# A change to a kernel

A Trainium2 kernel in raw Bass. Each change is traced through the code before it is run; then its result is given, and at the end why.

## The inputs

The reference program's inputs, by name, type and shape:

~~~text
L0_attn_a_x: float32 [2, 1024, 128]
L0_attn_a_w_attn: float32 [128, 384]
L0_attn_a_w_proj: float32 [128, 128]
L0_attn_a_lambda_q1: float32 [4]
L0_attn_a_lambda_q2: float32 [4]
L0_attn_a_lambda_k1: float32 [4]
L0_attn_a_lambda_k2: float32 [4]
L0_attn_a_gamma: float32 [8]
L0_attn_b_Wq: float32 [128, 1024]
L0_attn_b_bq: float32 [1024]
L0_attn_b_Wk: float32 [128, 1024]
L0_attn_b_bk: float32 [1024]
L0_attn_b_Wv: float32 [128, 1024]
L0_attn_b_bv: float32 [1024]
L0_attn_b_Wo: float32 [1024, 128]
L0_attn_b_bo: float32 [128]
L0_ffn_W: float32 [128, 128]
L0_ffn_Wp: float32 [32, 128]
L0_ffn_bp: float32 [32]
L0_ffn_sim: float32 [32, 4]
L0_ffn_temp: float32 [1]
L0_ffn_Wd0: float32 [1, 128]
L0_ffn_Wu0: float32 [128, 1]
L0_ffn_Wd1: float32 [2, 128]
L0_ffn_Wu1: float32 [128, 2]
L0_ffn_Wd2: float32 [4, 128]
L0_ffn_Wu2: float32 [128, 4]
L0_ffn_Wd3: float32 [8, 128]
L0_ffn_Wu3: float32 [128, 8]
~~~

## The kernel

This version passes the check below. Parts that the changes do not touch are left out, as marked.

~~~python
from contextlib import ExitStack
import concourse.bass as bass
from concourse import mybir
F32 = mybir.dt.float32
BF16 = mybir.dt.bfloat16
ALU = mybir.AluOpType
ACT = mybir.ActivationFunctionType
X = mybir.AxisListType.X
P = 128
D = 128
BATCH = 2
T = 1024
NT = T // P
TILES = BATCH * NT
EPS = 1e-5
NEG = -1e30
BIG = 3e38
LAMBDA_INIT = 0.2
A_HD = 4
A_V = 8
GROUPS = 8
# ... lines 22 to 25 left out
C = 64
HID = H * C
JB = 2
CHUNKS = C // JB
# ... lines 30 to 42 left out
PROJ = 32
E = 4
R_PAD = 8
CLAMP_MAX = 4.605170185988092
FT = 4
class Count:
    def __init__(self, sem, per, first=0):
        self.sem, self.per, self.first, self.n = sem, per, first, 0
    def at(self, it, k):
        return it * self.per + (self.first + k)
    def next(self, it):
        self.n += 1
        return self.at(it, self.n)
    def check(self):
        assert self.n == self.per, (self.sem, self.n, self.per)
def phase_a1(nc, x_all, w, ident, rows_q, rows_k, v_nat, pw):
    S = TILES // FT
    with ExitStack() as ctx:
        sb = lambda n, s, d=F32: ctx.enter_context(nc.sbuf_tensor("a1_" + n, s, d))
        sem = lambda n, per: Count(ctx.enter_context(nc.semaphore("a1_" + n)), per)
# ... lines 63 to 67 left out
        ps_t = ctx.enter_context(nc.psum_tensor("a1_ps_t", [P, FT * P], F32))
        ps = ctx.enter_context(nc.psum_tensor("a1_ps", [P, 3, FT * P], F32))
        dve_step = sem("dve_step", 19)
# ... lines 71 to 74 left out
        block = ctx.enter_context(nc.Block())
        @block.vector
        def _(dve):
            with dve.Fori(0, S) as s:
                layernorm(nc, dve, dve_step, x_all[:, bass.ds(s * FT, FT), :], xn, sq, st, rstd_ready, s)
                for i, rows in enumerate((rows_q, rows_k)):
                    dve.wait_ge(qkv_psum.sem, qkv_psum.at(s, i + 1))
                    nc.vector.tensor_scalar(res[:], ps[:, i, :], 1.0 / A_HD if i == 0 else 1.0, None, ALU.mult).then_inc(dve_step.sem, 1)
                    dve.wait_ge(dve_step.sem, dve_step.next(s))
                    for part in range(3):
                        dst = rows[:, part, bass.ds(s * FT * P, FT * P)]
                        nc.vector.tensor_copy(dst, res[:]).then_inc(dve_step.sem, 1)
                        dve.wait_ge(dve_step.sem, dve_step.next(s))
                        if part < 2:
                            nc.vector.tensor_tensor(res[:], res[:], dst, ALU.subtract).then_inc(dve_step.sem, 1)
                            dve.wait_ge(dve_step.sem, dve_step.next(s))
                dve.wait_ge(qkv_psum.sem, qkv_psum.at(s, 3))
                nc.vector.tensor_copy(v_nat[:, bass.ds(s * FT, FT), :], ps[:, 2, :].rearrange("p (n d) -> p n d", n=FT)).then_inc(dve_step.sem, 1)
                dve.wait_ge(dve_step.sem, dve_step.next(s))
            dve_step.check()
        @block.gpsimd
        def _(pool):
            with pool.Fori(0, S) as s:
                pool.wait_ge(dve_step.sem, dve_step.at(s, 5))
                nc.gpsimd.tensor_tensor(st[:, 3, :], st[:, 2, :], pw[:, 0:FT], ALU.pow).then_inc(rstd_ready.sem, 1)
        @block.scalar
        def _(act):
            with act.Fori(0, S) as s:
                act.wait_ge(xnT_psum.sem, xnT_psum.at(s, 1))
                nc.scalar.copy(xnT[:], ps_t[:]).then_inc(xnT_ready.sem, 1)
        @block.tensor
        def _(pe):
            with pe.Fori(0, S) as s:
                pe.wait_ge(dve_step.sem, dve_step.at(s, 6))
                for n in range(FT):
                    last = nc.tensor.transpose(ps_t[:, n * P:(n + 1) * P], xn[:, n, :], ident[:])
                last.then_inc(xnT_psum.sem, 1)
                pe.wait_ge(xnT_ready.sem, xnT_ready.at(s, 1))
                for i in range(2):
                    nc.tensor.matmul(ps[:, i, :], w[:, i * D:(i + 1) * D], xnT[:], start=True, stop=True).then_inc(qkv_psum.sem, 1)
                for n in range(FT):
                    last = nc.tensor.matmul(ps[:, 2, n * P:(n + 1) * P], xnT[:, n * P:(n + 1) * P], w[:, 2 * D:3 * D],
                                            start=True, stop=True)
                last.then_inc(qkv_psum.sem, 1)
def layernorm(nc, dve, dve_step, x, xn, sq, st, rstd_ready, s):
    n = xn.shape[1]
    bc = lambda i: st[:, i, :].unsqueeze(2).broadcast_to([P, n, D])
    nc.vector.tensor_reduce(st[:, 0, :], x, X, ALU.add).then_inc(dve_step.sem, 1)
    dve.wait_ge(dve_step.sem, dve_step.next(s))
    nc.vector.scalar_tensor_tensor(xn[:], bc(0), -1.0 / D, x, ALU.mult, ALU.add).then_inc(dve_step.sem, 1)
    dve.wait_ge(dve_step.sem, dve_step.next(s))
    nc.vector.tensor_tensor(sq[:], xn[:], xn[:], ALU.mult).then_inc(dve_step.sem, 1)
    dve.wait_ge(dve_step.sem, dve_step.next(s))
    nc.vector.tensor_reduce(st[:, 1, :], sq[:], X, ALU.add).then_inc(dve_step.sem, 1)
    dve.wait_ge(dve_step.sem, dve_step.next(s))
    nc.vector.tensor_scalar(st[:, 2, :], st[:, 1, :], 1.0 / D, EPS, ALU.mult, ALU.add).then_inc(dve_step.sem, 1)
    dve.wait_ge(dve_step.sem, dve_step.next(s))
    dve.wait_ge(rstd_ready.sem, rstd_ready.at(s, 1))
# ... lines 133 to 177 stand in the diff
                if part < 2:
                    nc.gpsimd.tensor_tensor(k["bias"][:], k["bias"][:], bias_parts[:, part, :],
                                            ALU.subtract).then_inc(bias_step.sem, 1)
                    pool.wait_ge(bias_step.sem, bias_step.next(0))
        @block.sync
        def _(sp):
            sp.wait_ge(bias_step.sem, 5)
            for part in range(3):
                sp.dma_start(k["bias3"][part:part + 1].rearrange("p i c -> p (i c)"), bias_parts[:, part, :]).then_inc(bias_moved, 16)
# ... lines 187 to 321 stand in the diff
    with ExitStack() as ctx:
        sb = lambda n, s, d=F32: ctx.enter_context(nc.sbuf_tensor("a3_" + n, s, d))
        sem = lambda n, per: Count(ctx.enter_context(nc.semaphore("a3_" + n)), per)
        sq = sb("sq", [P, FT * HV, A_V])
        ms = sb("ms", [P, 3, FT * HV])
        nrm = sb("nrm", [P, FT * HV, A_V])
        nT = sb("nT", [P, FT * P])
        ps_t = ctx.enter_context(nc.psum_tensor("a3_ps_t", [P, FT * P], F32))
        ps_o = ctx.enter_context(nc.psum_tensor("a3_ps_o", [P, FT, D], F32))
        dve_step = sem("dve_step", 6)
        rms_ready = sem("rms_ready", 1)
        nT_psum = sem("nT_psum", 1)
        nT_ready = sem("nT_ready", 1)
        o_psum = sem("o_psum", 1)
        block = ctx.enter_context(nc.Block())
        @block.vector
        def _(dve):
            with dve.Fori(0, S) as s:
                a = att[:, bass.ds(s * FT, FT), :].rearrange("p n (h c) -> p (n h) c", c=A_V)
                nc.vector.tensor_tensor(sq[:], a, a, ALU.mult).then_inc(dve_step.sem, 1)
                dve.wait_ge(dve_step.sem, dve_step.next(s))
                nc.vector.tensor_reduce(ms[:, 0, :], sq[:], X, ALU.add).then_inc(dve_step.sem, 1)
                dve.wait_ge(dve_step.sem, dve_step.next(s))
                nc.vector.tensor_scalar(ms[:, 1, :], ms[:, 0, :], 1.0 / A_V, EPS, ALU.mult, ALU.add).then_inc(dve_step.sem, 1)
                dve.wait_ge(dve_step.sem, dve_step.next(s))
                dve.wait_ge(rms_ready.sem, rms_ready.at(s, 1))
                nc.vector.tensor_tensor(nrm[:], a, ms[:, 2, :].unsqueeze(2).broadcast_to([P, FT * HV, A_V]), ALU.mult).then_inc(dve_step.sem, 1)
                dve.wait_ge(dve_step.sem, dve_step.next(s))
                nc.vector.tensor_tensor(nrm[:], nrm[:], gamma8[:].unsqueeze(1).broadcast_to([P, FT * HV, A_V]), ALU.mult).then_inc(dve_step.sem, 1)
                dve.wait_ge(dve_step.sem, dve_step.next(s))
                dve.wait_ge(o_psum.sem, o_psum.at(s, 1))
                xs = x_all[:, bass.ds(s * FT, FT), :]
                nc.vector.tensor_tensor(xs, ps_o[:], xs, ALU.add).then_inc(dve_step.sem, 1)
                dve.wait_ge(dve_step.sem, dve_step.next(s))
            dve_step.check()
        @block.gpsimd
        def _(pool):
            with pool.Fori(0, S) as s:
                pool.wait_ge(dve_step.sem, dve_step.at(s, 3))
                nc.gpsimd.tensor_tensor(ms[:, 2, :], ms[:, 1, :], pw[:, 0:FT * HV], ALU.pow).then_inc(rms_ready.sem, 1)
        @block.scalar
        def _(act):
            with act.Fori(0, S) as s:
                act.wait_ge(nT_psum.sem, nT_psum.at(s, 1))
                nc.scalar.copy(nT[:], ps_t[:]).then_inc(nT_ready.sem, 1)
        @block.tensor
        def _(pe):
            with pe.Fori(0, S) as s:
                pe.wait_ge(dve_step.sem, dve_step.at(s, 5))
                for n in range(FT):
                    last = nc.tensor.transpose(ps_t[:, n * P:(n + 1) * P],
                                               nrm[:, n * HV:(n + 1) * HV, :].rearrange("p h c -> p (h c)"), ident[:])
                last.then_inc(nT_psum.sem, 1)
                pe.wait_ge(nT_ready.sem, nT_ready.at(s, 1))
                for n in range(FT):
                    last = nc.tensor.matmul(ps_o[:, n, :], nT[:, n * P:(n + 1) * P], w_proj[:], start=True, stop=True)
                last.then_inc(o_psum.sem, 1)
def phase_f(nc, tag, x_all, k, out_dram):
    S = TILES // FT
    with ExitStack() as ctx:
        sb = lambda n, s, d=F32: ctx.enter_context(nc.sbuf_tensor(f"{tag}_{n}", s, d))
        sem = lambda n, per: Count(ctx.enter_context(nc.semaphore(f"{tag}_{n}")), per)
# ... lines 384 to 393 left out
        psum = lambda n, s: ctx.enter_context(nc.psum_tensor(f"{tag}_{n}", s, F32))
# ... lines 395 to 399 left out
        ps_o = psum("ps_o", [P, FT, D])
        dve_step = sem("dve_step", 25)
# ... lines 402 to 406 left out
        exp_done = sem("exp_done", 1)
# ... lines 408 to 410 left out
        stored = ctx.enter_context(nc.semaphore(f"{tag}_stored"))
        block = ctx.enter_context(nc.Block())
        @block.vector
        def _(dve):
            with dve.Fori(0, S) as s:
                xs = x_all[:, bass.ds(s * FT, FT), :]
                row = lambda i: r1[:, i, :]
                bc = lambda i: r1[:, i, :].unsqueeze(2).broadcast_to([P, FT, E])
                layernorm(nc, dve, dve_step, xs, xn, sq, st, rstd_ready, s)
                dve.wait_ge(p_psum.sem, p_psum.at(s, 1))
                nc.vector.tensor_scalar(pr[:, 0, :], ps_p[:], k["bp"][:], None, ALU.add).then_inc(dve_step.sem, 1)
                dve.wait_ge(dve_step.sem, dve_step.next(s))
                nc.vector.tensor_tensor(pr[:, 1, :], pr[:, 0, :], pr[:, 0, :], ALU.mult).then_inc(dve_step.sem, 1)
# ... lines 424 to 430 left out
                nc.vector.reciprocal(row(1), row(0)).then_inc(dve_step.sem, 1)
                dve.wait_ge(dve_step.sem, dve_step.next(s))
                nc.vector.tensor_tensor(g[:, 0], lg[:, :, 0:E], bc(1), ALU.mult).then_inc(dve_step.sem, 1)
                dve.wait_ge(dve_step.sem, dve_step.next(s))
                nc.vector.tensor_reduce(row(2), g[:, 0], X, ALU.max).then_inc(dve_step.sem, 1)
                dve.wait_ge(dve_step.sem, dve_step.next(s))
                nc.vector.tensor_tensor(g[:, 1], g[:, 0], bc(2), ALU.subtract).then_inc(dve_step.sem, 1)
                dve.wait_ge(dve_step.sem, dve_step.next(s))
                dve.wait_ge(exp_done.sem, exp_done.at(s, 1))
                nc.vector.tensor_reduce(row(3), g[:, 2], X, ALU.add).then_inc(dve_step.sem, 1)
                dve.wait_ge(dve_step.sem, dve_step.next(s))
                nc.vector.reciprocal(row(4), row(3)).then_inc(dve_step.sem, 1)
                dve.wait_ge(dve_step.sem, dve_step.next(s))
                nc.vector.tensor_tensor(g[:, 3], g[:, 2], bc(4), ALU.mult).then_inc(dve_step.sem, 1)
                dve.wait_ge(dve_step.sem, dve_step.next(s))
                nc.vector.tensor_reduce(row(5), g[:, 3], X, ALU.max).then_inc(dve_step.sem, 1)
# ... lines 447 to 449 left out
                nc.vector.tensor_tensor(g[:, 5], g[:, 4], k["rank4"][:].unsqueeze(1).broadcast_to([P, FT, E]), ALU.mult).then_inc(dve_step.sem, 1)
                dve.wait_ge(dve_step.sem, dve_step.next(s))
                nc.vector.tensor_reduce(row(6), g[:, 5], X, ALU.max).then_inc(dve_step.sem, 1)
# ... lines 453 to 455 left out
                nc.vector.tensor_tensor(g[:, 5], g[:, 4], g[:, 3], ALU.mult).then_inc(dve_step.sem, 1)
                dve.wait_ge(dve_step.sem, dve_step.next(s))
                nc.vector.tensor_tensor(down[:].rearrange("p n e r -> p (n e) r"),
                                        ps_d[:].rearrange("p n (e r) -> p (n e) r", e=E),
                                        g[:, 5].rearrange("p n e -> p (n e)").unsqueeze(2)
                                        .broadcast_to([P, FT * E, R_PAD]), ALU.mult).then_inc(dve_step.sem, 1)
                dve.wait_ge(dve_step.sem, dve_step.next(s))
                dve.wait_ge(o_psum.sem, o_psum.at(s, 1))
                nc.vector.tensor_tensor(xs, ps_o[:], xs, ALU.add).then_inc(dve_step.sem, 1)
                dve.wait_ge(dve_step.sem, dve_step.next(s))
            dve_step.check()
        @block.gpsimd
        def _(pool):
            with pool.Fori(0, S) as s:
# ... lines 470 to 474 left out
        def _(act):
            with act.Fori(0, S) as s:
                act.wait_ge(xnT_psum.sem, xnT_psum.at(s, 1))
                nc.scalar.copy(xnT[:], ps_t[:]).then_inc(xnT_ready.sem, 1)
                act.wait_ge(dve_step.sem, dve_step.at(s, 14))
                nc.scalar.activation(g[:, 2], g[:, 1], ACT.Exp).then_inc(exp_done.sem, 1)
                act.wait_ge(dT_psum.sem, dT_psum.at(s, 1))
                nc.scalar.copy(downT[:], ps_dT[:]).then_inc(dT_ready.sem, 1)
        @block.tensor
        def _(pe):
            with pe.Fori(0, S) as s:
                tile = lambda n: slice(n * P, (n + 1) * P)
                pe.wait_ge(dve_step.sem, dve_step.at(s, 6))
                for n in range(FT):
                    last = nc.tensor.transpose(ps_t[:, tile(n)], xn[:, n, :], k["ident"][:])
# ... lines 490 to 500 left out
                for n in range(FT):
                    last = nc.tensor.transpose(ps_dT[:, tile(n)], down[:, n].rearrange("p e r -> p (e r)"), k["ident"][:])
                last.then_inc(dT_psum.sem, 1)
                pe.wait_ge(dT_ready.sem, dT_ready.at(s, 1))
                for n in range(FT):
                    nc.tensor.matmul(ps_o[:, n, :], xnT[:, tile(n)], k["wT"][:], start=True, stop=False)
                    last = nc.tensor.matmul(ps_o[:, n, :], downT[:, tile(n)], k["wu"][:], start=False, stop=True)
                last.then_inc(o_psum.sem, 1)
        if out_dram is not None:
            @block.sync
            def _(sp):
# ... lines 512 to 515 left out
def phase_b(nc, x_all, k):
    with ExitStack() as ctx:
        sb = lambda n, s, d=F32: ctx.enter_context(nc.sbuf_tensor("b_" + n, s, d))
        sem = lambda n, per: Count(ctx.enter_context(nc.semaphore("b_" + n)), per)
# ... lines 520 to 533 left out
        acc = ctx.enter_context(nc.psum_tensor("b_acc", [P, 4, H, C // 2], F32))
        stage = ctx.enter_context(nc.psum_tensor("b_stage", [P, 4, 512], F32))
# ... lines 536 to 547 left out
        exp_done = sem("exp_done", CHUNKS)
# ... lines 549 to 555 left out
        block = ctx.enter_context(nc.Block())
        DH = H - POOL_HEADS
        def all_tiles(eng, tile):
            tile(0, 0, True, False)
            with eng.Fori(0, (TILES - 2) // 2) as u:
# ... lines 561 to 568 left out
        def keys(t, buf, at, h=slice(0, H)):
            c = ORDER[at]
            n = C - JB * c
            return t[:, buf, h, JB * c:JB * c + JB].unsqueeze(3).broadcast_to([P, t[:, buf, h].shape[1], JB, n])
        def queries(t, buf, at):
            c = ORDER[at]
            n = C - JB * c
            return t[:, buf, :, JB * c:C].unsqueeze(2).broadcast_to([P, H, JB, n])
        def flat(t, buf):
            return t[:, buf].rearrange("p h c -> p (h c)")
        def folds_until(at):
            return sum((c in FOLD_EV) + (c in FOLD_P) for c in ORDER[:at + 1])
# ... lines 581 to 585 left out
        def _(dve):
            def multiply(it, buf, c, first):
                if c >= P_RING or not first:
                    dve.wait_ge(summed.sem, summed.at(it, c - P_RING + 1))
                pc = chunk(p_ring, c)
                nc.vector.tensor_tensor(pc, queries(q, buf, c), keys(key, buf, c), ALU.mult).then_inc(product.sem, 1)
                dve.wait_ge(product.sem, product.at(it, 2 * c + 1))
                corner = pc[:, :, :, 0:JB]
                nc.vector.tensor_tensor(corner, corner, k["corner"][:].unsqueeze(1).broadcast_to([P, H, JB, JB]),
                                        ALU.min).then_inc(product.sem, 1)
            def fold(it, c):
# ... lines 597 to 599 left out
                for ring, which in ((ev_ring, FOLD_EV), (p_ring, FOLD_P)):
                    if ORDER[c] in which:
                        t = chunk(ring, c)
                        nc.vector.tensor_tensor(t[:, :, 0], t[:, :, 0], t[:, :, 1], ALU.add).then_inc(folded.sem, 1)
            def norm(it):
                xn_step.n = 0
                layernorm(nc, dve, xn_step, x_all[:, bass.ds(it, 1), :], xn, sq, st, rstd_ready, it)
            def maxima(it, buf, part):
                if part == 0:
                    dve.wait_ge(qkv_taken.sem, qkv_taken.at(it, 2))
                    nc.vector.tensor_tensor_scan(flat(m, buf), k["reset_max"][:], flat(key, buf), 0.0,
                                                 ALU.min, ALU.max).then_inc(m_step.sem, 1)
                elif part == 1:
                    nc.vector.tensor_tensor_scan(kmin[:].rearrange("p h c -> p (h c)"), k["reset_min"][:], flat(key, buf), 0.0,
                                                 ALU.max, ALU.min).then_inc(m_step.sem, 1)
                else:
                    dve.wait_ge(m_step.sem, m_step.at(it, 2))
                    nc.vector.tensor_tensor(m[:, buf], m[:, buf], q[:, buf], ALU.mult).then_inc(m_step.sem, 1)
                    nc.vector.tensor_tensor(kmin[:], kmin[:], q[:, buf], ALU.mult).then_inc(m_step.sem, 1)
# ... lines 619 to 621 left out
            def divide(it):
                dve.wait_ge(sums_taken.sem, sums_taken.at(it, 2))
                nc.vector.reciprocal(sums[:, 1], sums[:, 1]).then_inc(divided.sem, 1)
                dve.wait_ge(divided.sem, divided.at(it, 1))
                nc.vector.tensor_tensor(sums[:, 0], sums[:, 0], sums[:, 1], ALU.mult).then_inc(divided.sem, 1)
            def residual(it):
                dve.wait_ge(o_psum.sem, o_psum.at(it, 1))
                nc.vector.tensor_tensor(osum[:, 0, :], stage[:, 2, 0:D], k["bo"][:], ALU.add).then_inc(x_step.sem, 1)
                dve.wait_ge(x_step.sem, x_step.at(it, 1))
                xs = x_all[:, bass.ds(it, 1), :]
                nc.vector.tensor_tensor(xs, xs, osum[:], ALU.add).then_inc(x_step.sem, 1)
            def tile(it, buf, first, last):
                for c in range(CHUNKS):
                    coming = ahead_of(it, buf, last, c, MULTIPLY_AHEAD)
                    if coming:
                        multiply(*coming, first and c + MULTIPLY_AHEAD < CHUNKS)
# ... lines 638 to 640 left out
                    dve.wait_ge(exp_done.sem, exp_done.at(it, c + 1))
                    if c >= EV_RING or not first:
                        dve.wait_ge(summed.sem, summed.at(it, c - EV_RING + 1))
                    nc.vector.tensor_tensor(ev[:, 0:DH], pc[:, 0:DH], keys(val, buf, c, slice(0, DH)),
                                            ALU.mult).then_inc(ev_dve.sem, 1)
                    if c > 0:
                        fold(it, c - 1)
                    if not first and c == DIVIDE_AT:
                        divide(it - 1)
                    if not first and c == RESIDUAL_AT:
# ... lines 651 to 659 left out
            for part in range(3):
                maxima(0, 0, part)
# ... lines 662 to 667 left out
        def _(pool):
# ... lines 669 to 671 left out
            def shift(it, buf, c):
                pool.wait_ge(product.sem, product.at(it, 2 * c + 2))
                pc = chunk(p_ring, c)
                nc.gpsimd.tensor_tensor(pc, pc, queries(m, buf, c), ALU.subtract).then_inc(shifted.sem, 1)
            def tile(it, buf, first, last):
                for c in range(CHUNKS):
# ... lines 678 to 680 left out
                    pool.wait_ge(exp_done.sem, exp_done.at(it, c + 1))
                    if c >= EV_RING or not first:
                        pool.wait_ge(summed.sem, summed.at(it, c - EV_RING + 1))
                    pc, ev = chunk(p_ring, c), chunk(ev_ring, c)
                    nc.gpsimd.tensor_tensor(ev[:, DH:H], pc[:, DH:H], keys(val, buf, c, slice(DH, H)),
                                            ALU.mult).then_inc(ev_pool.sem, 1)
# ... lines 687 to 693 left out
        def _(act):
            def copy_xnT(it):
                act.wait_ge(xnT_psum.sem, xnT_psum.at(it, 1))
                nc.scalar.copy(xnT[:], stage[:, 0, 0:P]).then_inc(xnT_ready.sem, 1)
            def take(it, buf, i):
                act.wait_ge(qkv_psum.sem, qkv_psum.at(it, i + 1))
                src = stage[:, 2 * (i % 2):2 * (i % 2) + 2, :].rearrange("p a b -> p (a b)")
                nc.scalar.activation(flat((q, key, val)[i], buf), src, ACT.Copy,
                                     scale=0.125 if i == 0 else 1.0).then_inc(qkv_taken.sem, 1)
            def copy_oT(it):
                act.wait_ge(oT_psum.sem, oT_psum.at(it, 1))
                nc.scalar.copy(oT[:], stage[:, 0:2, :].rearrange("p a b -> p (a b)")).then_inc(oT_ready.sem, 1)
            def tile(it, buf, first, last):
                for c in range(CHUNKS):
                    act.wait_ge(shifted.sem, shifted.at(it, c + 1))
                    pc = chunk_flat(p_ring, c)
                    nc.scalar.activation(pc, pc, ACT.Exp).then_inc(exp_done.sem, 1)
                    if not first and c == COPY_O_AT:
# ... lines 712 to 717 left out
                for w in range(2):
                    nc.scalar.copy(sums[:, w].rearrange("p h (a i) -> p a h i", a=2),
# ... lines 720 to 726 left out
        def _(pe):
            def turn_xn(it):
                pe.wait_ge(xn_step.sem, xn_step.at(it, 6))
                nc.tensor.transpose(stage[:, 0, 0:P], xn[:, 0, :], k["ident"][:]).then_inc(xnT_psum.sem, 1)
            def qkv(it, i):
# ... lines 732 to 734 left out
                for half in range(2):
                    last = nc.tensor.matmul(stage[:, 2 * (i % 2) + half, :], xnT[:],
                                            k["wqkv"][:, i, half * 512:(half + 1) * 512], start=True, stop=False)
                    last = nc.tensor.matmul(stage[:, 2 * (i % 2) + half, :], k["ones3"][:],
                                            k["bias3"][:, i, half * 512:(half + 1) * 512], start=False, stop=True)
                last.then_inc(qkv_psum.sem, 1)
            def turn_o(it):
                pe.wait_ge(divided.sem, divided.at(it, 2))
                of = sums[:, 0].rearrange("p h c -> p (h c)")
                for i in range(HID // P):
                    last = nc.tensor.transpose(stage[:, i // 4, i % 4 * P:(i % 4 + 1) * P], of[:, i * P:(i + 1) * P],
                                               k["ident"][:])
# ... lines 747 to 753 left out
            def tile(it, buf, first, last_tile):
                for c in range(CHUNKS):
                    if c == 0 and not first:
# ... lines 757 to 762 left out
                    for w, (ring, which) in enumerate(((ev_ring, FOLD_EV), (p_ring, FOLD_P))):
                        src = chunk(ring, c)
                        last_j = 0 if ORDER[c] in which else JB - 1
                        for half in range(2):
                            lo, hi = max(j0, half * 32), half * 32 + 32
                            if lo >= hi:
                                continue
                            closes = all(max(JB * d, half * 32) >= hi for d in ORDER[c + 1:])
                            for j in range(last_j + 1):
                                last = nc.tensor.matmul(acc[:, 2 * w + half, :, lo - 32 * half:], k["ident"][:],
                                                        src[:, :, j, lo - j0:hi - j0],
                                                        start=c == 0 and j == 0, stop=closes and j == last_j)
                    last.then_inc(summed.sem, 1)
                    if not first and c == TURN_O_AT:
                        turn_o(it - 1)
                    if not first and c == PROJECT_AT:
# ... lines 779 to 791 left out
def build(nc, a, out):
    with ExitStack() as ctx, ExitStack() as ctx_a:
        sb = lambda n, s, d=F32: ctx.enter_context(nc.sbuf_tensor(n, s, d))
        sb_a = lambda n, s, d=F32: ctx_a.enter_context(nc.sbuf_tensor(n, s, d))
        x_all = sb("x_all", [P, TILES, D])
        k = {}
        for name, shape, dt in (
            ("ident", [P, P], F32), ("wT", [P, D], F32), ("wpT", [P, PROJ], F32), ("wdT", [P, E * R_PAD], F32),
# ... lines 800 to 805 left out
        for name, shape in (("pw", [P, 64]), ("ph", [P, 64]), ("ones32", [PROJ, PROJ]), ("simn", [PROJ, E]), ("lam", [P, 1]),
                            ("gamma8", [P, A_V]), ("tmp", [P, 4, A_HD])):
# ... lines 808 to 811 left out
        for name, shape, dt in (
            ("w_attn", [P, 3 * D], F32), ("w_proj", [P, D], F32), ("ident_b", [P, P], BF16), ("mask", [P, P], BF16),
            ("mask_t", [P, P], BF16), ("sel_q", [P, 3, GROUPS * P], BF16), ("sel_k", [P, 3, GROUPS * P], BF16),
            ("one_rows", [P, 1], F32), ("bias", [1, 3 * HID], F32), ("lams", [P, 4, A_HD], F32), ("gamma", [P, A_V], F32),
# ... lines 816 to 818 left out
        loaded = ctx.enter_context(nc.semaphore("loaded"))
        filled = ctx.enter_context(nc.semaphore("filled"))
        dve_step = Count(ctx.enter_context(nc.semaphore("k_dve_step")), 0)
        act_step = Count(ctx.enter_context(nc.semaphore("k_act_step")), 0)
        pool_step = Count(ctx.enter_context(nc.semaphore("k_pool_step")), 0)
        norm_psum = ctx.enter_context(nc.semaphore("norm_psum"))
        with ExitStack() as ctx2:
            ps = ctx2.enter_context(nc.psum_tensor("k_ps", [PROJ, E], F32))
            block = ctx2.enter_context(nc.Block())
            n_loads = 16 * (len(loads) + 1)
            @block.sync
            def _(sp):
# ... lines 831 to 834 left out
            def _(act):
# ... lines 836 to 838 left out
                nc.scalar.activation(k["lams"][:, 0, 0:2], k["lams"][:, 2, 0:2], ACT.Exp).then_inc(act_step.sem, 1)
                act.wait_ge(dve_step.sem, dve_step.at(0, 3))
                nc.scalar.activation(t32[:, 4, 1:2], t32[:, 4, 0:1], ACT.Exp).then_inc(act_step.sem, 1)
            @block.gpsimd
            def _(pool):
# ... lines 844 to 851 left out
            def _(pe):
                pe.wait_ge(filled, 4)
                pe.wait_ge(dve_step.sem, dve_step.at(0, 4))
                nc.tensor.matmul(ps[:], k["ones32"][:], t32[:, 0, :], start=True, stop=True).then_inc(norm_psum, 1)
            @block.vector
            def _(dve):
                dve.wait_ge(loaded, n_loads)
                lams = k["lams"]
                nc.vector.tensor_tensor(k["tmp"][:, 0:2, :], lams[:, 0:4:2, :], lams[:, 1:4:2, :], ALU.mult).then_inc(dve_step.sem, 1)
                dve.wait_ge(dve_step.sem, dve_step.next(0))
                nc.vector.tensor_reduce(lams[:, 2, 0:2], k["tmp"][:, 0:2, :], X, ALU.add).then_inc(dve_step.sem, 1)
# ... lines 863 to 865 left out
                nc.vector.tensor_tensor(t32[:, 0, :], k["sim"][:], k["sim"][:], ALU.mult).then_inc(dve_step.sem, 1)
                dve.wait_ge(dve_step.sem, dve_step.next(0))
                dve.wait_ge(norm_psum, 1)
                nc.vector.tensor_copy(t32[:, 1, :], ps[:]).then_inc(dve_step.sem, 1)
# ... lines 870 to 873 left out
                nc.vector.reciprocal(t32[:, 5, :], t32[:, 3, :]).then_inc(dve_step.sem, 1)
                dve.wait_ge(dve_step.sem, dve_step.next(0))
                nc.vector.tensor_tensor(t32[:, 0, :], k["sim"][:], t32[:, 5, :], ALU.mult).then_inc(dve_step.sem, 1)
                dve.wait_ge(dve_step.sem, dve_step.next(0))
                dve.wait_ge(act_step.sem, act_step.at(0, 2))
                nc.vector.tensor_scalar(k["simn"][:], t32[:, 0, :], t32[:, 4, 1:2], None, ALU.mult).then_inc(dve_step.sem, 1)
                dve.wait_ge(dve_step.sem, dve_step.next(0))
                nc.vector.tensor_tensor(k["tmp"][:, 3, 0:1], lams[:, 0, 0:1], lams[:, 0, 1:2], ALU.subtract).then_inc(dve_step.sem, 1)
                dve.wait_ge(dve_step.sem, dve_step.next(0))
                nc.vector.tensor_scalar(k["lam"][:], k["tmp"][:, 3, 0:1], LAMBDA_INIT, None, ALU.add).then_inc(dve_step.sem, 1)
                dve.wait_ge(dve_step.sem, dve_step.next(0))
                nc.vector.tensor_scalar(k["gamma8"][:], k["gamma"][:], 1.0 - LAMBDA_INIT, None, ALU.mult).then_inc(dve_step.sem, 1)
                dve.wait_ge(dve_step.sem, dve_step.next(0))
        rows_q = sb_a("rows_q", [P, 3, BATCH * T], BF16)
        rows_k = sb_a("rows_k", [P, 3, BATCH * T], BF16)
        v_nat = sb_a("v_nat", [P, TILES, D])
        att = sb_a("att", [P, TILES, D])
        phase_a1(nc, x_all, k["w_attn"], k["ident"], rows_q, rows_k, v_nat, k["pw"])
# ... lines 892 to 897 left out
def kernel(**inputs):
# ... lines 899 to 905 left out
    rows = lambda v, n=P: np.ascontiguousarray(np.broadcast_to(v, (n,) + v.shape))
# ... lines 907 to 930 left out
    for name, terms in (("sel_q", TERM_Q), ("sel_k", TERM_K)):
        sel = np.zeros((P, 3, GROUPS, 4, 32), np.float32)
# ... lines 933 to 946 left out
    first = (np.arange(HID) % C == 0)
# ... lines 948 to 960 left out
~~~

## The check

Each version is built for the chip and then run in the instruction-level simulator with its race detector on. The run must end, and the outputs must be finite and agree with the reference within bounds. A version can fail by a data race, a semaphore race, a deadlock, NaN or inf, wrong values, a read of memory that it has not written, or a refusal by the build. The simulator fills memory that was never written with NaN and refuses most reads of bytes that still belong to an earlier tile.

## Change 1, to the kernel above

~~~diff
--- before.py
+++ after.py
@@ -133,45 +133,64 @@
     nc.vector.tensor_tensor(xn[:], xn[:], bc(3), ALU.mult).then_inc(dve_step.sem, 1)
     dve.wait_ge(dve_step.sem, dve_step.next(s))
 def phase_a2(nc, rows_q, rows_k, v_nat, att, k):
+    JOBS = BATCH * GROUPS
     with ExitStack() as ctx:
         sb = lambda n, s, d=F32: ctx.enter_context(nc.sbuf_tensor("a2_" + n, s, d))
         sem = lambda n, per, first=0: Count(ctx.enter_context(nc.semaphore("a2_" + n)), per, first)
-        rq = sb("rq", [P, T], BF16)
-        rk = sb("rk", [P, T], BF16)
-        v1 = sb("v1", [P, NT, 2, 32])
+        rq = sb("rq", [P, 2, T], BF16)
+        rk = sb("rk", [P, 2, T], BF16)
+        v1 = sb("v1", [P, 2, NT, 2, 32])
+        half_max = sb("half_max", [P, 2, NT, 4])
         negm = sb("negm", [P, NT, 4])
         mrows = sb("mrows", [P, NT, P], BF16)
         ex = sb("ex", [P, 4, T])
         o_sb = sb("o_sb", [P, T])
         rd = sb("rd", [P, NT, 4])
         oh = sb("oh", [P, NT, 4, A_V])
-        ps = ctx.enter_context(nc.psum_tensor("a2_ps", [P, 8, 512], F32))
-        ready = sem("ready", 2)
         bias_parts = sb("bias_parts", [1, 3, 3 * HID], BF16)
+        ps_st = ctx.enter_context(nc.psum_tensor("a2_ps_st", [P, 2, 2, 512], F32))
+        ps_o = ctx.enter_context(nc.psum_tensor("a2_ps_o", [P, 2, 512], F32))
+        ps_f = ctx.enter_context(nc.psum_tensor("a2_ps_f", [P, 2, 512], F32))
+        ready = sem("ready", 3)
         bias_step = sem("bias_step", 5)
         bias_moved = ctx.enter_context(nc.semaphore("a2_bias_moved"))
-        dve_step = sem("dve_step", 12, 1)
+        units = [(t, hh, piece) for t in range(NT) for piece in range(t // 4 + 1) for hh in range(4)]
+        steps = [(sbk, hh) for sbk in range(NT) for hh in range(4)]
+        max_step = sem("max_step", 6)
         rows_psum = sem("rows_psum", 3)
         rows_sb = sem("rows_sb", 3)
-        units = [(t, (0, 1, 2, 3)) for t in range(4)] + [(t, hh) for t in range(4, NT) for hh in ((0, 1), (2, 3))]
         sc_psum = sem("sc_psum", len(units))
         max_done = sem("max_done", len(units))
-        steps = [(sbk, hh) for sbk in range(NT) for hh in range(4)]
+        v1_ready = sem("v1_ready", 1)
         st_psum = sem("st_psum", len(steps))
         exp_done = sem("exp_done", len(steps))
         av_done = sem("av_done", len(steps), 1)
         o_copied = sem("o_copied", 1)
         oT_psum = sem("oT_psum", 1)
-        v1_ready = sem("v1_ready", 1)
+        out_step = sem("out_step", 7, 1)
         block = ctx.enter_context(nc.Block())
-        def base(u):
-            return 4 * (u % 2)
+        LAG = 3
+        ROWS_AT, KEYS_AT, UNITS_FROM = 2, 4, 6
+        def units_after(n):
+            if n < UNITS_FROM:
+                return 0
+            width = [NT - sbk for sbk, _ in steps]
+            return len(units) * sum(width[UNITS_FROM:n + 1]) // sum(width[UNITS_FROM:])
+        def all_jobs(eng, first_half, both, second_half):
+            first_half(0, 0, 0)
+            with eng.Fori(0, GROUPS - 1) as g:
+                both(g, 0, 2 * g, g, 1, 2 * g + 1)
+                both(g, 1, 2 * g + 1, g + 1, 0, 2 * g + 2)
+            both(GROUPS - 1, 0, JOBS - 2, GROUPS - 1, 1, JOBS - 1)
+            second_half(GROUPS - 1, 1, JOBS - 1)
         @block.gpsimd
         def _(pool):
             nc.gpsimd.memset(mrows[:], 0.0).then_inc(ready.sem, 1)
-            nc.gpsimd.memset(v1[:, :, :, A_V + 1:], 0.0)
-            nc.gpsimd.memset(v1[:, :, :, 0:A_V], 0.0)
-            nc.gpsimd.memset(v1[:, :, :, A_V:A_V + 1], 1.0).then_inc(ready.sem, 1)
+            nc.gpsimd.memset(half_max[:], BIG).then_inc(ready.sem, 1)
+            for b in range(2):
+                nc.gpsimd.memset(v1[:, b, :, :, A_V + 1:], 0.0)
+                last = nc.gpsimd.memset(v1[:, b, :, :, A_V:A_V + 1], 1.0)
+            last.then_inc(ready.sem, 1)
             for part in range(3):
                 nc.gpsimd.tensor_copy(bias_parts[:, part, :], k["bias"][:]).then_inc(bias_step.sem, 1)
                 pool.wait_ge(bias_step.sem, bias_step.next(0))
@@ -187,135 +206,183 @@
             sp.wait_ge(bias_moved, 48)
         @block.tensor
         def _(pe):
-            pe.wait_ge(ready.sem, 2)
+            pe.wait_ge(ready.sem, 3)
             pe.sem_inc(av_done.sem, 1)
-            with pe.Fori(0, BATCH) as b, pe.Fori(0, GROUPS) as g:
-                it = b * GROUPS + g
-                def spread(sel, rows, bank, stop):
-                    for half in range(2):
-                        for part in range(3):
-                            last = nc.tensor.matmul(ps[:, bank + half, :], sel[:, part, bass.ds(g * P, P)],
-                                                    rows[:, part, bass.ds(b * T + half * 512, 512)],
-                                                    start=part == 0, stop=stop and part == 2)
-                    return last
-                pe.wait_ge(dve_step.sem, dve_step.at(it, 0))
-                spread(k["sel_q"], rows_q, 0, True).then_inc(rows_psum.sem, 1)
-                spread(k["sel_k"], rows_k, 2, True).then_inc(rows_psum.sem, 1)
-                pe.wait_ge(rows_sb.sem, rows_sb.at(it, 2))
-                for u, (t, heads) in enumerate(units):
-                    if u >= 2:
-                        pe.wait_ge(max_done.sem, max_done.at(it, u - 1))
-                    n = (t + 1) * P
-                    for i, hh in enumerate(heads):
-                        r = slice(32 * hh, 32 * hh + 32)
-                        bank = base(u) + i * (4 // len(heads))
-                        for c in range(0, n, 512):
-                            w = min(512, n - c)
-                            nc.tensor.matmul(ps[:, bank + c // 512, 0:w], rq[r, t * P:(t + 1) * P], rk[r, c:c + w],
-                                             start=True, stop=c + w < n)
-                        c = t * P
-                        last = nc.tensor.matmul(ps[:, bank + c // 512, c % 512:c % 512 + P], k["ident_b"][:], k["mask"][:],
-                                                start=False, stop=True)
-                    last.then_inc(sc_psum.sem, 1)
-                pe.wait_ge(dve_step.sem, dve_step.at(it, 5))
-                spread(k["sel_q"], rows_q, 0, False)
+            def spread(g, b, it, sel, rows):
+                for half in range(2):
+                    for part in range(3):
+                        last = nc.tensor.matmul(ps_f[:, half, :], sel[:, part, bass.ds(g * P, P)],
+                                                rows[:, part, b * T + half * 512:b * T + half * 512 + 512],
+                                                start=part == 0, stop=part == 2)
+                last.then_inc(rows_psum.sem, 1)
+            def rows_of_q(g, b, it, first):
+                if not first:
+                    pe.wait_ge(out_step.sem, out_step.at(it - 1, 0))
+                spread(g, b, it, k["sel_q"], rows_q)
+            def rows_of_k(g, b, it):
+                pe.wait_ge(rows_sb.sem, rows_sb.at(it, 1))
+                spread(g, b, it, k["sel_k"], rows_k)
+            def unit(b, it, u):
+                t, hh, piece = units[u]
+                if u == 0:
+                    pe.wait_ge(rows_sb.sem, rows_sb.at(it, 2))
+                if u >= 2:
+                    pe.wait_ge(max_done.sem, max_done.at(it, u - 1))
+                r = slice(32 * hh, 32 * hh + 32)
+                lo, hi = piece * 512, min((t + 1) * P, piece * 512 + 512)
+                diagonal = piece == t // 4
+                last = nc.tensor.matmul(ps_f[:, u % 2, 0:hi - lo], rq[r, b, t * P:(t + 1) * P], rk[r, b, lo:hi],
+                                        start=True, stop=not diagonal)
+                if diagonal:
+                    last = nc.tensor.matmul(ps_f[:, u % 2, hi - lo - P:hi - lo], k["ident_b"][:], k["mask"][:],
+                                            start=False, stop=True)
+                last.then_inc(sc_psum.sem, 1)
+            def maxima_rows(it):
+                pe.wait_ge(max_step.sem, max_step.at(it, 6))
                 for t in range(NT):
-                    last = nc.tensor.matmul(ps[:, t // 4, t % 4 * P:(t % 4 + 1) * P], mrows[:, t, :], k["ident_b"][:],
-                                            start=False, stop=t % 4 == 3)
+                    last = nc.tensor.matmul(ps_f[:, t // 4, t % 4 * P:(t % 4 + 1) * P], mrows[:, t, :], k["ident_b"][:],
+                                            start=True, stop=True)
                 last.then_inc(rows_psum.sem, 1)
-                pe.wait_ge(rows_sb.sem, rows_sb.at(it, 3))
-                pe.wait_ge(v1_ready.sem, v1_ready.at(it, 1))
-                LAG = 3
-                def values(n):
-                    sbk, hh = steps[n]
-                    pe.wait_ge(exp_done.sem, exp_done.at(it, n + 1))
-                    t0 = sbk * P
-                    for lo, hi in ((0, 512), (512, T)):
-                        lo = max(lo, t0)
-                        if lo < hi:
-                            last = nc.tensor.matmul(ps[32 * hh:32 * hh + 32, 6 + lo // 512, lo % 512:(hi - 1) % 512 + 1],
-                                                    v1[:, sbk, hh // 2, :], ex[:, n % 4, lo - t0:hi - t0],
-                                                    start=sbk == 0, stop=sbk == (3 if hi == 512 else NT - 1))
-                    last.then_inc(av_done.sem, 1)
-                for n, (sbk, hh) in enumerate(steps):
-                    if n >= 3:
-                        pe.wait_ge(exp_done.sem, exp_done.at(it, n - 2))
-                    r = slice(32 * hh, 32 * hh + 32)
-                    width = T - sbk * P
-                    bank = 2 * (n % 3)
-                    for c in range(0, width, 512):
-                        w = min(512, width - c)
-                        last = nc.tensor.matmul(ps[:, bank + c // 512, 0:w], rk[r, sbk * P:(sbk + 1) * P],
-                                                rq[r, sbk * P + c:sbk * P + c + w], start=True, stop=c > 0)
-                        if c == 0:
-                            last = nc.tensor.matmul(ps[:, bank, 0:P], k["ident_b"][:], k["mask_t"][:], start=False, stop=True)
-                    last.then_inc(st_psum.sem, 1)
-                    if n >= LAG:
-                        values(n - LAG)
-                for n in range(len(steps) - LAG, len(steps)):
-                    values(n)
+            def scores(b, it, n):
+                sbk, hh = steps[n]
+                if n == 0:
+                    pe.wait_ge(rows_sb.sem, rows_sb.at(it, 3))
+                if n >= 2:
+                    pe.wait_ge(exp_done.sem, exp_done.at(it, n - 1))
+                r = slice(32 * hh, 32 * hh + 32)
+                width = T - sbk * P
+                for c in range(0, width, 512):
+                    w = min(512, width - c)
+                    last = nc.tensor.matmul(ps_st[:, n % 2, c // 512, 0:w], rk[r, b, sbk * P:(sbk + 1) * P],
+                                            rq[r, b, sbk * P + c:sbk * P + c + w], start=True, stop=c > 0)
+                    if c == 0:
+                        last = nc.tensor.matmul(ps_st[:, n % 2, 0, 0:P], k["ident_b"][:], k["mask_t"][:], start=False, stop=True)
+                last.then_inc(st_psum.sem, 1)
+            def values(b, it, n, first):
+                sbk, hh = steps[n]
+                if n == 0:
+                    pe.wait_ge(v1_ready.sem, v1_ready.at(it, 1))
+                    if not first:
+                        pe.wait_ge(o_copied.sem, o_copied.at(it - 1, 1))
+                pe.wait_ge(exp_done.sem, exp_done.at(it, n + 1))
+                t0 = sbk * P
+                for lo, hi in ((0, 512), (512, T)):
+                    lo = max(lo, t0)
+                    if lo < hi:
+                        last = nc.tensor.matmul(ps_o[32 * hh:32 * hh + 32, lo // 512, lo % 512:(hi - 1) % 512 + 1],
+                                                v1[:, b, sbk, hh // 2, :], ex[:, n % 4, lo - t0:hi - t0],
+                                                start=sbk == 0, stop=sbk == (3 if hi == 512 else NT - 1))
+                last.then_inc(av_done.sem, 1)
+            def turn(it):
                 pe.wait_ge(o_copied.sem, o_copied.at(it, 1))
                 for t in range(NT):
-                    last = nc.tensor.transpose(ps[:, t // 4, t % 4 * P:(t % 4 + 1) * P], o_sb[:, t * P:(t + 1) * P], k["ident"][:])
+                    last = nc.tensor.transpose(ps_f[:, t // 4, t % 4 * P:(t % 4 + 1) * P], o_sb[:, t * P:(t + 1) * P], k["ident"][:])
                 last.then_inc(oT_psum.sem, 1)
+            def first_half(g, b, it):
+                rows_of_q(g, b, it, True)
+                rows_of_k(g, b, it)
+                for u in range(len(units)):
+                    unit(b, it, u)
+                maxima_rows(it)
+            def both(g, b, it, g1, b1, it1, alone=False):
+                for n in range(len(steps)):
+                    scores(b, it, n)
+                    if not alone:
+                        if n == ROWS_AT:
+                            rows_of_q(g1, b1, it1, False)
+                        if n == KEYS_AT:
+                            rows_of_k(g1, b1, it1)
+                        for u in range(units_after(n - 1), units_after(n)):
+                            unit(b1, it1, u)
+                    if n >= LAG:
+                        values(b, it, n - LAG, isinstance(it, int) and it == 0)
+                for n in range(len(steps) - LAG, len(steps)):
+                    values(b, it, n, False)
+                if not alone:
+                    maxima_rows(it1)
+                    pe.wait_ge(rows_sb.sem, rows_sb.at(it1, 3))
+                else:
+                    pe.wait_ge(out_step.sem, out_step.at(it, 0))
+                turn(it)
+            all_jobs(pe, first_half, both, lambda g, b, it: both(g, b, it, None, None, None, True))
         @block.scalar
         def _(act):
-            with act.Fori(0, BATCH) as b, act.Fori(0, GROUPS) as g:
-                it = b * GROUPS + g
-                flat = lambda lo: ps[:, lo:lo + 2, :].rearrange("p a b -> p (a b)")
+            flat = lambda t: t.rearrange("p a b -> p (a b)")
+            def rows_of_q(b, it):
                 act.wait_ge(rows_psum.sem, rows_psum.at(it, 1))
-                nc.scalar.copy(rq[:], flat(0)).then_inc(rows_sb.sem, 1)
+                nc.scalar.copy(rq[:, b, :], flat(ps_f[:])).then_inc(rows_sb.sem, 1)
+            def rows_of_k(b, it):
                 act.wait_ge(rows_psum.sem, rows_psum.at(it, 2))
-                nc.scalar.activation(rk[:], flat(2), ACT.Identity, bias=k["one_rows"][:]).then_inc(rows_sb.sem, 1)
-                act.wait_ge(rows_psum.sem, rows_psum.at(it, 3))
-                nc.scalar.copy(rq[:], flat(0)).then_inc(rows_sb.sem, 1)
+                nc.scalar.activation(rk[:, b, :], flat(ps_f[:]), ACT.Identity, bias=k["one_rows"][:]).then_inc(rows_sb.sem, 1)
+            def first_half(g, b, it):
+                rows_of_q(b, it)
+                rows_of_k(b, it)
+            def both(g, b, it, g1, b1, it1, alone=False):
                 for n, (sbk, hh) in enumerate(steps):
                     act.wait_ge(st_psum.sem, st_psum.at(it, n + 1))
                     if n >= 4:
                         act.wait_ge(av_done.sem, av_done.at(it, n - 3))
                     width = T - sbk * P
-                    nc.scalar.activation(ex[:, n % 4, 0:width], flat(2 * (n % 3))[:, 0:width], ACT.Exp).then_inc(exp_done.sem, 1)
+                    nc.scalar.activation(ex[:, n % 4, 0:width], flat(ps_st[:, n % 2])[:, 0:width], ACT.Exp).then_inc(exp_done.sem, 1)
+                    if not alone and n == ROWS_AT + 1:
+                        rows_of_q(b1, it1)
+                    if not alone and n == KEYS_AT + 1:
+                        rows_of_k(b1, it1)
                 act.wait_ge(av_done.sem, av_done.at(it, len(steps)))
-                nc.scalar.copy(o_sb[:], flat(6)).then_inc(o_copied.sem, 1)
+                nc.scalar.copy(o_sb[:], flat(ps_o[:])).then_inc(o_copied.sem, 1)
+            all_jobs(act, first_half, both, lambda g, b, it: both(g, b, it, None, None, None, True))
         @block.vector
         def _(dve):
-            dve.wait_ge(ready.sem, 2)
-            dve.sem_inc(dve_step.sem, 1)
-            with dve.Fori(0, BATCH) as b, dve.Fori(0, GROUPS) as g:
-                it = b * GROUPS + g
-                dve.wait_ge(av_done.sem, av_done.at(it, 0))
+            dve.wait_ge(ready.sem, 3)
+            dve.sem_inc(out_step.sem, 1)
+            def first_half(g, b, it, first=True):
+                if not first:
+                    dve.wait_ge(av_done.sem, av_done.at(it - 1, 0))
                 nc.vector.tensor_copy(
-                    v1[:, :, :, 0:A_V],
-                    v_nat[:, bass.ds(b * NT, NT), bass.ds(g * 2 * A_V, 2 * A_V)].rearrange("p n (v c) -> p n v c", v=2)).then_inc(v1_ready.sem, 1)
-                for u, (t, heads) in enumerate(units):
+                    v1[:, b, :, :, 0:A_V],
+                    v_nat[:, b * NT:(b + 1) * NT, bass.ds(g * 2 * A_V, 2 * A_V)].rearrange("p n (v c) -> p n v c", v=2)
+                ).then_inc(v1_ready.sem, 1)
+                for u, (t, hh, piece) in enumerate(units):
                     dve.wait_ge(sc_psum.sem, sc_psum.at(it, u + 1))
-                    n = (t + 1) * P
-                    src = ps[:, base(u):base(u) + 4, :].rearrange("p (h a) c -> p h (a c)", h=len(heads))[:, :, 0:n]
-                    nc.vector.tensor_reduce(negm[:, t, heads[0]:heads[-1] + 1], src, X, ALU.max, negate=True).then_inc(max_done.sem, 1)
+                    width = min((t + 1) * P, piece * 512 + 512) - piece * 512
+                    nc.vector.tensor_reduce(half_max[:, piece, t, hh:hh + 1], ps_f[:, u % 2, 0:width], X, ALU.max,
+                                            negate=True).then_inc(max_done.sem, 1)
                 dve.wait_ge(max_done.sem, max_done.at(it, len(units)))
+                max_step.n = 0
+                nc.vector.tensor_tensor(negm[:], half_max[:, 0], half_max[:, 1], ALU.min).then_inc(max_step.sem, 1)
+                dve.wait_ge(max_step.sem, max_step.next(it))
                 for part in range(3):
                     dst = mrows[:].rearrange("p n (h r) -> p n h r", h=4)[:, :, :, M_ROW + part]
-                    nc.vector.tensor_copy(dst, negm[:]).then_inc(dve_step.sem, 1)
-                    dve.wait_ge(dve_step.sem, dve_step.next(it))
+                    nc.vector.tensor_copy(dst, negm[:]).then_inc(max_step.sem, 1)
+                    dve.wait_ge(max_step.sem, max_step.next(it))
                     if part < 2:
-                        nc.vector.tensor_tensor(negm[:], negm[:], dst, ALU.subtract).then_inc(dve_step.sem, 1)
-                        dve.wait_ge(dve_step.sem, dve_step.next(it))
+                        nc.vector.tensor_tensor(negm[:], negm[:], dst, ALU.subtract).then_inc(max_step.sem, 1)
+                        dve.wait_ge(max_step.sem, max_step.next(it))
+                dve.wait_ge(rows_psum.sem, rows_psum.at(it, 3))
+                nc.vector.tensor_tensor(rq[:, b, :], rq[:, b, :], ps_f[:].rearrange("p a b -> p (a b)"),
+                                        ALU.add).then_inc(rows_sb.sem, 1)
+            def second_half(g, b, it):
                 dve.wait_ge(oT_psum.sem, oT_psum.at(it, 1))
-                o4 = ps[:, 0:2, :].rearrange("p a (n h c) -> p (a n) h c", n=4, h=4)
-                nc.vector.reciprocal(rd[:], o4[:, :, :, A_V]).then_inc(dve_step.sem, 1)
-                dve.wait_ge(dve_step.sem, dve_step.next(it))
+                out_step.n = 0
+                o4 = ps_f[:].rearrange("p a (n h c) -> p (a n) h c", n=4, h=4)
+                nc.vector.reciprocal(rd[:], o4[:, :, :, A_V]).then_inc(out_step.sem, 1)
+                dve.wait_ge(out_step.sem, out_step.next(it))
                 sub1 = rd[:].rearrange("p n (v s) -> p n v s", s=2)[:, :, :, 1]
-                nc.vector.tensor_scalar(sub1, sub1, k["lam"][:], None, ALU.mult).then_inc(dve_step.sem, 1)
-                dve.wait_ge(dve_step.sem, dve_step.next(it))
+                nc.vector.tensor_scalar(sub1, sub1, k["lam"][:], None, ALU.mult).then_inc(out_step.sem, 1)
+                dve.wait_ge(out_step.sem, out_step.next(it))
                 for n in range(0, NT, 2):
                     nc.vector.tensor_tensor(oh[:, n:n + 2], o4[:, n:n + 2, :, 0:A_V],
-                                            rd[:, n:n + 2].unsqueeze(3).broadcast_to([P, 2, 4, A_V]), ALU.mult).then_inc(dve_step.sem, 1)
-                    dve.wait_ge(dve_step.sem, dve_step.next(it))
+                                            rd[:, n:n + 2].unsqueeze(3).broadcast_to([P, 2, 4, A_V]),
+                                            ALU.mult).then_inc(out_step.sem, 1)
+                    dve.wait_ge(out_step.sem, out_step.next(it))
                 oh5 = oh[:].rearrange("p n (v s) c -> p n v s c", s=2)
-                dst = att[:, bass.ds(b * NT, NT), bass.ds(g * 2 * A_V, 2 * A_V)].rearrange("p n (v c) -> p n v c", v=2)
-                nc.vector.tensor_tensor(dst, oh5[:, :, :, 0, :], oh5[:, :, :, 1, :], ALU.subtract).then_inc(dve_step.sem, 1)
-                dve.wait_ge(dve_step.sem, dve_step.next(it))
-            dve_step.check()
+                dst = att[:, b * NT:(b + 1) * NT, bass.ds(g * 2 * A_V, 2 * A_V)].rearrange("p n (v c) -> p n v c", v=2)
+                nc.vector.tensor_tensor(dst, oh5[:, :, :, 0, :], oh5[:, :, :, 1, :], ALU.subtract).then_inc(out_step.sem, 1)
+                dve.wait_ge(out_step.sem, out_step.next(it))
+            def both(g, b, it, g1, b1, it1):
+                first_half(g1, b1, it1, False)
+                second_half(g, b, it)
+            all_jobs(dve, first_half, both, second_half)
 def phase_a3(nc, x_all, att, w_proj, ident, gamma8, pw):
     S = TILES // FT
     HV = D // A_V
~~~

### Trace

1. Hunks in order.
- Setup: `rq`, `rk`, `v1` gain a depth of 2 and `half_max` is new. `ps` splits into `ps_st` (4 banks), `ps_o` (2) and `ps_f` (2).
- `ready` goes to 3. `dve_step` becomes `max_step` (6) and `out_step` (7, first 1). `units` is rebuilt, and `all_jobs` overlaps job it with job it+1.
- Pool: memsets of `half_max` and of `v1` columns 8 and 9..31. The memset of columns 0:8 is gone.
- Tensor: `spread`, `unit`, `maxima_rows`, `scores`, `values`, `turn`, interleaved by `both`.
- Scalar: copies of q and k rows move between exps.
- Vector: `first_half` and `second_half`. Maxima go through `half_max`, and the maxima rows are added into `rq`.

2. Space. PSUM: 4 + 2 + 2 = 8 banks, exactly the eight that exist and that `ps` held. SBUF per partition: rq +2 KiB, rk +2 KiB, v1 +2 KiB, half_max 256 bytes. Growth is small and the full total cannot be formed from the printed lines.

3. Job order. `first_half(0,0,0)`. Trip g=0 gives both(job 0, next 1), both(job 1, next 2). Trip g=3: jobs 6/7, 7/8. Trip g=6: 12/13, 13/14. Then both(14, 15), then second_half(15). All 16 jobs get each half once, with b equal to the parity of the job. Here b is also the batch and g the group, so both batches are covered.

4. Initial contents. Pool increments `ready` after mrows, after half_max and after the last v1 memset, 3 in all; PE and DVE wait for 3. Are v1 columns 0:8 written before PE reads them? DVE copies `v_nat` into `v1[:, b, :, :, 0:A_V]` with v1_ready, and `values` n=0 waits `v1_ready.at(it, 1)`. Columns 8..31 come from the memsets. half_max[:,1,t<4] is never reduced into and keeps BIG = 3e38, which is finite and loses the `min`.

5. Units. t=0..3 give 16, t=4..7 give 32, total 48. u=0: t=0, piece 0, hi=128, diagonal, mask at columns 0:128. A middle one, t=5, piece 0: 0:512, start and stop both True. t=5, piece 1: lo 512, hi 768, mask at 128:256. Last, t=7: lo 512, hi 1024, mask at 384:512. Negated maxima combined by `min` give minus the overall maximum, so the sense is right.
`units_after`: width[6:] sums to 144-46=98. n=6 gives 48*7//98=3, n=31 gives 48. Every unit is issued once.

6. Does a unit overwrite a bank before it is read? Bank u%2: for u=2 the wait is `max_done.at(it, 1)`, unit 0's reduce. For u=0 and 1, `rows_sb.at(it,2)` shows that the scalar engine has read the k rows. `maxima_rows` waits `max_step.at(it,6)`: one min, three copies, two subtractions, 6. These follow DVE's wait for all 48 reduces.

7. Maxima rows use start=True four times per bank. Does a later start erase earlier columns? The Trainium skill's PSUM page says first_mm clears bits of the bank, not data, so each 128-column piece remains; nothing accumulates there.
DVE then adds ps_f into rq: one PSUM input, one bf16 SBUF input, bf16 SBUF output, which is legal. mrows is zero outside M_ROW..M_ROW+2 of each head. The TERM lists are left out, so that sel_q gives zero at those rows is not printed. The removed path accumulated onto the same sel_q result in PSUM and then rounded it to bf16. The parts are bf16 values, so adding them to zero is exact.

8. ps_f between jobs. In both(it, it+1), `rows_of_q` waits `out_step.at(it, 0)` = 7*it+1. second_half makes 1+1+4+1 = 7 increments and sem_inc supplies 1, so that value means job it-1 has been read out. For it=0 it is 1. The maxima rows of job 0 were read before `scores` n=0 passed `rows_sb.at(0,3)`.
`rows_of_k` waits for the q copy. `turn(it)` comes after `rows_sb.at(it1, 3)`, or after `out_step.at(15,0)` = 106 for job 15. No PE write finds an unread ps_f.

9. rq/rk[b1] last served job it-1. Its PE reads precede this PE's `rows_psum` increment; the skill's tensor page says matmuls complete in program order. The scalar engine's overwrite waits on that increment. DVE's add waits `rows_psum.at(it,3)`, issued after all units that read rq.
v1[b1]: DVE waits `av_done.at(it1-1, 0)` = 32*(it1-1)+1, which means all values through job it1-2 are done, the last user of that half.

10. ps_st, ex, ps_o, o_sb. scores n=2 waits `exp_done.at(it,1)`, exp 0; n=31 waits 30, exp 29. At n=0 and 1, the preceding job's values have waited for all 32 exps. ex slot n%4: n=4 waits av_done for value 0. For n<4 the scalar engine has already waited for all 32 of the preceding job.
ps_o is rewritten only after `o_copied.at(it-1,1)`. o_sb is rewritten after av_done of the next job, which follows `turn(it)` on PE.

11. Job 0 runs inside the Fori with it=2*g, so `isinstance(it, int)` is false and the `first` bypass never fires. The wait becomes o_copied >= (2g-1)+1 = 2g, that is 0 at g=0. It is met at once and nothing needs protection, since ps_o is fresh. For g=3 it is 6, meaning jobs 0..5 are copied: correct. The expression has an intermediate of -1 at g=0; whether the builder minds is not shown. This remains a small open risk.

12. Deadlock around the interleave. PE n=2: rows_of_q. PE n=3: scores 3, values 0. Scalar: exp 3, then rows_of_q. PE n=4: scores 4 (exp_done 3), rows_of_k (needs rows_sb 1, after exp 3: reachable), values 1. Scalar: exp 4 needs av_done of value 0; exp 5 needs st 6 and value 1, then the k copy. PE n=6: scores 6 needs exp_done 5, and unit 0 needs the k copy: reachable.
DVE is in first_half(it1) and answers each unit. At the tail, max_step 6 comes from DVE, rows_sb 3 from DVE after rows_psum 3, o_copied from the scalar engine, then oT_psum frees second_half. Nothing circles.

13. Semaphore producers. rows_sb has two incrementing engines: scalar gives 1 and 2, DVE gives 3. DVE's follows rows_psum 3, which follows both copies through PE. The next job's first follows PE's wait for 3, so each value has one meaning. sem_inc on av_done and on out_step precedes every other increment of the same engine's stream.

14. Row tiles. A unit writes one bank from row tile 32*hh, then from the full array with ident_b. The skill warns about different row tiles of one tiling mode in one bank; here the second matmul uses the whole array, and successive units use alternate banks with a reduce between reuses. `scores` keeps the form of the removed lines.

15. Weighing. No fault was found. The riskiest new access is the shared ps_f between turn(it), DVE's read of it, and rows_of_q of job it+2; the line `pe.wait_ge(out_step.sem, out_step.at(it - 1, 0))` closes it. What remains is the zero wait of step 11 and the unseen selection tables. The forecast is a pass.

Verdict before the run: it passes the check (chance of passing: 82 in 100).

### Result

The version passed the check.

## Why change 1 passed

A near version failed with a data race:

~~~text
PsumBankConflict: PSUM bank conflict (core 0): PE WRITE(a2_ps_f) and the earlier DVE READ(a2_ps_f) both use PSUM bank 6, partitions 0-31, and nothing orders them: the earlier instruction is DVE instruction #1086 and engine PE is only synchronized with DVE instructions through #1082.
Prior Instruction I-3564 : DVE TensorTensor wait:S[a2_out_step]>=102 out=[dt.float32@a2_oh_set+64:[[256, 128], [1, 64]]] in=[dt.float32@a2_ps_f_set+256:[[1024, 128], [32, 8], [1, 8]], dt.float32@a2_rd_set+8:[[32, 128], [1, 8], [0, 8]]] op=AluOpType.mult  update:S[a2_out_step]++1
[cut]
~~~

From that version to this one:

~~~diff
--- before.py
+++ after.py
@@ -302,4 +302,6 @@
                     maxima_rows(it1)
                     pe.wait_ge(rows_sb.sem, rows_sb.at(it1, 3))
+                else:
+                    pe.wait_ge(out_step.sem, out_step.at(it, 0))
                 turn(it)
             all_jobs(pe, first_half, both, lambda g, b, it: both(g, b, it, None, None, None, True))
~~~

The weak place is the last job, where PE's `both` runs with `alone` set. There `turn(15)` transposes into `ps_f`, while DVE may still be reading `ps_f` in `second_half` of job 14. Its wait on `o_copied.at(it, 1)` says only that the scalar engine has copied `ps_o`; it says nothing of DVE.

For earlier jobs `rows_of_q` of the next job waits for `out_step.at(it1 - 1, 0)`, and `rows_sb.at(it1, 3)` comes from DVE after it has finished the older `second_half`. Job 15 has no next job, so neither wait exists. The added `pe.wait_ge(out_step.sem, out_step.at(it, 0))` supplies the order. With 7 per job and first 1 it waits for 15*7+1 = 106, which is also `out_step.at(14, 7)`, the end of job 14's output.

The near version lacks only that wait. Its message names the DVE multiply that waits for 102 = `out_step.at(14, 3)`: the second `oh` product of job 14 (n=2, offset 64), reading bank 6. PE was synchronized only through DVE #1082, and the read is #1086. The PE write is likely a transpose of `turn(15)`; its instruction is not printed. The deciding rule comes from the message: PE and DVE may not use one PSUM bank and partitions with nothing ordering them. The Trainium skill's PSUM page states the same hazard.

The trace in hindsight. Step 8 decided it: `turn(it)` comes after `rows_sb.at(it1, 3)` "or after `out_step.at(15,0)` = 106 for job 15", which is the line the near version lacks. Step 15 instead credits the wait in `rows_of_q`, which guards the next fill and not the last turn.

One false step, 14: "A unit writes one bank from row tile 32*hh, then from the full array". The mask matmul is issued only if `diagonal`; 16 of the 48 units (t=4..7, piece 0) have one matmul only.

The pass settles the doubt of step 11 about the intermediate -1, and in the simulator the unseen selection tables of step 7. Whether row tiles matter on the chip, step 14, is not run.

To carry over. When jobs are software-pipelined over a shared PSUM buffer, trace the peeled last job by itself: waits that came with the next job's work are gone, so its write needs its own wait for the previous job's reader where no remaining wait implies that this reader is done.
